# A change to a kernel

A Trainium2 kernel in Tile. Each change is traced through the code before it is run; then its result is given, and at the end why.

## The inputs

The reference program's inputs, by name, type and shape:

~~~text
x: float32 [2, 512, 64, 64]
L0_conv_W_q: float32 [512, 512]
L0_conv_b_q: float32 [512]
L0_conv_W_kv: float32 [512, 1024]
L0_conv_b_kv: float32 [1024]
L0_conv_temperature: float32 [8, 1, 1]
L0_conv_query_embedding: float32 [8, 1, 64]
L0_conv_learnable_tokens: float32 [8, 64, 9]
L0_conv_learnable_bias: float32 [8, 1, 9]
L0_conv_W_sr: float32 [512, 512]
L0_conv_b_sr: float32 [512]
L0_conv_ln_g: float32 [512]
L0_conv_ln_b: float32 [512]
L0_conv_W_proj: float32 [512, 512]
L0_conv_b_proj: float32 [512]
L1_conv_w_q: float32 [512, 512]
L1_conv_w_off1: float32 [64]
L1_conv_b_off1: float32 [64]
L1_conv_w_off2: float32 [2, 64]
L1_conv_w_kv: float32 [1024, 512]
L1_conv_w_out: float32 [512, 512]
L1_conv_b_out: float32 [512]
L2_conv_w1: float32 [32, 512]
L2_conv_b1: float32 [32]
L2_conv_w2: float32 [512, 32]
L2_conv_b2: float32 [512]
L3_conv_Wq: float32 [512, 512]
L3_conv_Wk: float32 [512, 512]
L3_conv_Wv: float32 [512, 512]
L3_conv_Wo: float32 [512, 512]
L3_conv_proj: float32 [256, 64]
~~~

## The kernel

This version passes the check below. Parts that the changes do not touch are left out, as marked.

~~~python
from contextlib import ExitStack
from itertools import chain, cycle, islice
import concourse.bass as bass
import concourse.tile as tile
from concourse import mybir
from concourse._compat import with_exitstack
F32 = mybir.dt.float32
I32 = mybir.dt.int32
AF = mybir.ActivationFunctionType
ALU = mybir.AluOpType
AX = mybir.AxisListType
PSUM = bass.MemoryType.PSUM
P = 128
C = 512
KC = C // P
W = 64
N = W * W
TB = 512
NB = N // TB
NT = TB // P
# ... lines 21 to 25 left out
(C_ID, C_GRP, C_MEAN, C_ONE, C_E2, C_TAP, C_Y, C_X, C_MH, C_ROW, C_TAPW, C_E32, C_SR,
# ... lines 27 to 37 left out
def in_turn(*gens):
    gens = list(gens)
    while gens:
        gens = [g for g in gens if next(g, gens) is not gens]
class General:
    risk = None
    def __init__(self, tc, cst, vec):
        self.tc, self.nc = tc, tc.nc
        self.cst, self.vec = cst, vec
        self.ident = cst[:, C_ID:C_ID + P]
# ... lines 48 to 52 left out
    def group_stats(self, X, sp, pp, mv=None):
        nc = self.nc
        if mv is None:
# ... lines 56 to 61 left out
        ps = pp.tile([P, TB], F32, name="mm")
# ... lines 63 to 69 left out
        ps = pp.tile([P, TB], F32, name="mm")
# ... lines 71 to 73 left out
        nc.gpsimd.tensor_tensor(rstd, var, self.mhalf[:, :KC], ALU.pow)
# ... lines 75 to 78 left out
    def shift_bias(self, dst, w, nmean, pp, add=None):
        nc = self.nc
        oc_n = dst.shape[1]
        ps = pp.tile([P, TB], F32, name="mm")
# ... lines 83 to 86 left out
        if add is None:
# ... lines 88 to 92 left out
        ps = pp.tile([P, TB], F32, name="mm")
# ... lines 94 to 97 left out
    def project(self, ps, w, X, blk):
        for kc in range(KC):
            self.nc.tensor.matmul(ps, w[:, kc, :], X[:, kc, blk * TB:(blk + 1) * TB],
                                  start=(kc == 0), stop=(kc == KC - 1))
    def head_norm(self, out, raw, sq, sp, pp):
        nc = self.nc
        n = raw.free_size() // P
        ps = pp.tile([P, TB], F32, name="mm")
# ... lines 106 to 110 left out
        nc.gpsimd.tensor_tensor(rn[:, :2 * n], rn[:, :2 * n], self.mhalf[:, :2 * n], ALU.pow)
        re = sp.tile([P, 2 * NT, HD], F32, name="hn_re", bufs=1)
        nc.vector.tensor_copy(re[:, :2 * n], bcast(rn[:, :2 * n], 2, HD))
        ps = pp.tile([P, TB], F32, name="mm")
        for t in range(n):
            nc.tensor.transpose(ps[:, t * P:(t + 1) * P],
                                re[:, 2 * t:2 * t + 2].rearrange("p h c -> p (h c)"), self.ident)
# ... lines 118 to 127 left out
    def weighted(self, psO, prob, vals, h, sp, pp):
        nc = self.nc
        pTs = []
        for k2 in range(2):
            pT = sp.tile([P, TB], F32, name="pT", bufs=2)
            pTs.append(pT)
            ps = pp.tile([P, TB], F32, name="mm")
            for t in range(NT):
                nc.tensor.transpose(ps[:, t * P:(t + 1) * P], prob[:, t, k2 * P:(k2 + 1) * P],
                                    self.ident)
            if k2:
                nc.vector.tensor_copy(pT, ps)
            else:
                nc.scalar.copy(pT, ps)
# ... lines 142 to 144 left out
    def layer0(self, X, Y, sp_scale, tokT, d):
        tc, nc, vec = self.tc, self.nc, self.vec
        with tc.tile_pool(name="l0", bufs=1) as sp:
            xs = sp.tile([P, KC, NK], F32, name="xs")
            with tc.tile_pool(name="l0a", bufs=1) as wp, \
# ... lines 150 to 152 left out
                nmean, rstd, _ = self.group_stats(X, sp, pp)
                self.pooled_tokens(X, xs, w, nmean, rstd, wp, pp)
            with tc.tile_pool(name="l0b", bufs=2) as wp, \
# ... lines 156 to 165 left out
                for i, (_, attend) in enumerate(steps):
                    ahead = [steps[i + 1][0]()] if i + 1 < len(steps) else []
                    in_turn(attend(), *ahead)
# ... lines 169 to 184 left out
    def pooled_tokens(self, X, xs, w, nmean, rstd, wp, pp):
# ... lines 186 to 189 left out
        for blk in range(NB):
            for oc in range(KC):
                ps = pp.tile([P, TB], F32, name="mm")
                self.project(ps, w[:, :, oc * P:(oc + 1) * P], X, blk)
# ... lines 194 to 202 left out
        ps = pp.tile([P, TB], F32, name="mm")
# ... lines 204 to 209 left out
        ps = pp.tile([P, TB], F32, name="mm")
# ... lines 211 to 216 left out
        nc.gpsimd.tensor_tensor(rs, rs, self.mhalf[:, :2], ALU.pow)
        ps = pp.tile([P, TB], F32, name="mm")
        for t in range(2):
            nc.tensor.matmul(ps[:, t * P:(t + 1) * P], rs[:, t:t + 1].to_broadcast([P, P]),
                             self.ident, start=True, stop=True)
# ... lines 222 to 225 left out
    def local_chunk(self, X, Y, cc, xs, nmean, rstd, sp_scale, tokT, taps, d, wp, pps, pp, ppo):
# ... lines 227 to 229 left out
        def setup():
            w3 = wp.tile([P, 3, KC, P], F32, name="w3")
            for i, src in enumerate((d["W_q"][:, c0:c0 + P], d["W_kv"][:, c0:c0 + P],
# ... lines 233 to 258 left out
            for t in range(2):
                nc.tensor.transpose(ps[:, t * P:(t + 1) * P], vraw[:, t * P:(t + 1) * P],
                                    self.ident)
# ... lines 262 to 276 left out
        def projected(i, blk):
            ps = pp.tile([P, TB], F32, name="mm")
            self.project(ps, own["w3"][:, i], X, blk)
# ... lines 280 to 284 left out
        def keys(blk):
            kx = wp.tile([P, 10, W + 2], F32, name="kx", bufs=3)
            vx = wp.tile([P, 10, W + 2], F32, name="vx", bufs=3)
            halo[blk] = kx, vx
# ... lines 289 to 291 left out
            self.project(ps, own["w3"][:, 2], X, blk)
# ... lines 293 to 295 left out
            self.head_norm(kx[:, 1:9, 1:W + 1], raw, sq, wp, pp)
            for i, t in enumerate((kx, vx)):
# ... lines 298 to 307 left out
        def prepare(blk):
# ... lines 309 to 313 left out
            kx = halo[blk][0]
# ... lines 315 to 328 left out
            for k in range(9):
                dy, dx = divmod(k, 3)
                pr = wp.tile([P, TB], F32, name="prod", bufs=3)
                nc.vector.tensor_tensor(
                    pr.rearrange("p (y x) -> p y x", x=W),
                    qs.rearrange("p (y x) -> p y x", x=W),
                    kx[:, dy:dy + 8, dx:dx + W], ALU.mult)
# ... lines 336 to 340 left out
            nc.scalar.copy(loc, ps[:18, :])
            ps = pp.tile([P, TB], F32, name="mm")
            for t in range(NT):
                nc.tensor.transpose(ps[:, t * 18:(t + 1) * 18], loc[:, t * P:(t + 1) * P],
                                    self.ident[:18, :18])
            locT = wp.tile([P, NT, 18], F32, name="locT")
            nc.scalar.copy(locT, ps[:, :NT * 18].rearrange("p (t k) -> p t k", k=18))
            made[blk] = qs, lt, locT
            yield
        def attend(blk):
            qs, lt, locT = made.pop(blk)
# ... lines 352 to 379 left out
            for t in range(NT):
                nc.tensor.transpose(ps[:18, t * P:(t + 1) * P], locT[:, t, :], self.ident)
# ... lines 382 to 399 left out
    def layer1(self, X, Y, d):
# ... lines 401 to 405 left out
        with tc.tile_pool(name="l1", bufs=1) as sp:
# ... lines 407 to 411 left out
            with tc.tile_pool(name="l1f", bufs=1) as fp:
                feats = fp.tile([P, KC, NK], F32, name="feats")
                with tc.tile_pool(name="l1a", bufs=1) as wp, \
# ... lines 415 to 418 left out
                    nmean, rstd, _ = self.group_stats(X, sp, pp)
# ... lines 420 to 423 left out
                with tc.tile_pool(name="l1q", bufs=4, space=PSUM) as pp:
# ... lines 425 to 431 left out
                    for t in range(2):
# ... lines 433 to 436 left out
                        nc.scalar.copy(vals[:, t, :], ps)
            nc.vector.tensor_scalar(bq, bq, HD ** -0.5, None, ALU.mult)
            with tc.tile_pool(name="l1b", bufs=2) as wp, \
# ... lines 440 to 442 left out
                for blk in range(NB):
                    att = wp.tile([P, KC, TB], F32, name="att")
                    for cc in range(KC):
                        ps = pp.tile([P, TB], F32, name="mm")
                        self.project(ps, wq[:, :, cc * P:(cc + 1) * P], X, blk)
# ... lines 448 to 466 left out
                        nc.scalar.copy(att[:, cc, :], psO)
                    self.add_projected(X, wo, att, blk, pp, vec[:, V_BOUT:V_BOUT + KC])
    def add_projected(self, X, w, att, blk, pp, bias=None):
        nc = self.nc
        for oc in range(KC):
# ... lines 472 to 476 left out
            if bias is None:
# ... lines 478 to 557 left out
        ps = pp.tile([P, TB], F32, name="mm")
# ... lines 559 to 563 left out
        ps = pp.tile([P, TB], F32, name="mm")
# ... lines 565 to 593 left out
    def spread_max(self, out, in_, axis):
# ... lines 595 to 602 left out
        nc.scalar.copy(e_out, e_in)
    def pool_chunk(self, X, Y, cc, c0, d0, wts, sp, ppa):
# ... lines 605 to 609 left out
        for j in range(1, 7):
# ... lines 611 to 624 left out
            nc.vector.tensor_scalar(dg, self.ident, wts[:, j, cc:cc + 1], None, ALU.mult)
            p2 = Y[:, 2 + j % 2, :]
            for b in range(NB):
                if j == 1:
                    acc = ppa.tile([P, TB], F32, name="acc")
                    accs.append(acc)
# ... lines 631 to 635 left out
    def layer3(self, X, Y, d, dst, after_keys):
        tc, nc, vec = self.tc, self.nc, self.vec
        load = lambda w, name: nc.sync.dma_start(w, d[name].rearrange("(kc p) o -> p kc o", p=P))
        with tc.tile_pool(name="l3", bufs=1) as sp:
# ... lines 640 to 646 left out
            with tc.tile_pool(name="l3w", bufs=2) as ww:
# ... lines 648 to 651 left out
                with tc.tile_pool(name="l3a", bufs=1) as wp:
                    diag = wp.tile([P, N // P, NH], F32, name="diag")
                    with tc.tile_pool(name="l3p", bufs=2, space=PSUM) as pps, \
                            tc.tile_pool(name="l3q", bufs=4, space=PSUM) as pp:
                        nmean, rstd, _ = self.group_stats(X, sp, pp)
# ... lines 657 to 670 left out
    def feature_keys(self, X, Y, wk, nmean, rstd, proj, e2h, diag, wp, pps, pp):
# ... lines 672 to 676 left out
        for blk in range(NB):
            for cc in range(KC):
                ps = pp.tile([P, TB], F32, name="mm")
                self.project(ps, wk[:, :, cc * P:(cc + 1) * P], X, blk)
# ... lines 681 to 690 left out
        ps = pp.tile([P, TB], F32, name="mm")
        nc.tensor.transpose(ps[:NH, :P], t8, self.ident)
        m8 = wp.tile([NH, 1], F32, name="m8")
        nc.vector.tensor_reduce(m8, ps[:NH, :P], AX.X, ALU.max)
        ps = pp.tile([P, TB], F32, name="mm")
        nc.tensor.matmul(ps[:, :NH], m8.to_broadcast([NH, P]), self.ident[:NH, :NH], start=True,
# ... lines 697 to 703 left out
        ps = pp.tile([P, TB], F32, name="mm")
# ... lines 705 to 708 left out
    def context(self, X, Y, wv, nmean, rstd, proj, diag, ctxm, ksum, wp, pps, pp):
# ... lines 710 to 741 left out
        for g in range(NH):
            ps = pp.tile([P, TB], F32, name="mm")
            for m in range(2):
                nc.tensor.transpose(ps[:, m * HD:(m + 1) * HD], acc[:HD, g, m * P:(m + 1) * P],
                                    self.ident[:HD, :HD])
            nc.scalar.copy(ctxm[:, :, g, :], ps[:, :P].rearrange("p (m c) -> p m c", m=2))
        for i in range(0, NH, 2):
# ... lines 749 to 752 left out
            nc.scalar.copy(ksum[:, i:i + 2, :], ps.rearrange("p (h m) -> p h m", h=2))
    def feature_queries(self, X, wq, wo, nmean, rstd, proj, e2h, ctxm, ksum, dst, wp, pps, pp, ppo):
# ... lines 755 to 758 left out
        for blk in range(NB):
            att = wp.tile([P, KC, TB], F32, name="att", bufs=1)
            for cc in range(KC):
                ps = pp.tile([P, TB], F32, name="mm")
                self.project(ps, wq[:, :, cc * P:(cc + 1) * P], X, blk)
# ... lines 764 to 788 left out
                nc.scalar.copy(att[:, cc, :], psO)
# ... lines 790 to 811 left out
class Net(General):
# ... lines 813 to 824 left out
        ps = pp.tile([P, TB], F32, name="mm")
# ... lines 826 to 831 left out
    def layer1(self, X, Y, d):
        tc, nc, vec = self.tc, self.nc, self.vec
        with tc.tile_pool(name="l1", bufs=1) as sp:
# ... lines 835 to 840 left out
            with tc.tile_pool(name="l1a", bufs=1) as wp, \
# ... lines 842 to 845 left out
                nmean, rstd, _ = self.group_stats(X, sp, pp, self.mv)
# ... lines 847 to 851 left out
            with tc.tile_pool(name="l1c", bufs=1) as late:
# ... lines 853 to 868 left out
                with tc.tile_pool(name="l1b", bufs=2) as wp, \
# ... lines 870 to 877 left out
                    for i in range(len(steps) + 2):
# ... lines 879 to 882 left out
                        if 1 <= i <= len(steps):
                            blk, cc = steps[i - 1]
                            self.attended(Y[:, cc, blk * TB:(blk + 1) * TB], probs.pop(i - 1),
# ... lines 886 to 895 left out
    def query_and_sample(self, X, Y, wq, bq, ycoord, hatx, feats, top, wp, pp, ppk):
# ... lines 897 to 902 left out
        def query(blk):
            for cc in range(KC):
                ps = pp.tile([P, TB], F32, name="mm")
                self.project(ps, wq[:, :, cc * P:(cc + 1) * P], X, blk)
# ... lines 907 to 911 left out
        for blk in range(NB):
            if blk + 1 < NB:
                query(blk + 1)
            for t in range(blk * NT, (blk + 1) * NT):
# ... lines 916 to 924 left out
                for cc in range(KC):
                    nc.tensor.transpose(ps[:, cc * P:(cc + 1) * P], Y[:, cc, t * P:(t + 1) * P],
                                        self.ident)
                q = wp.tile([P, C], F32, name="q_tok", bufs=2)
                nc.scalar.copy(q, ps)
# ... lines 930 to 938 left out
    def layer2(self, X, Y, d):
        self.ahead = ExitStack()
        self.w3 = self.ahead.enter_context(self.tc.tile_pool(name="l3w", bufs=2))
# ... lines 942 to 949 left out
    def pool_chunk(self, X, Y, cc, c0, d0, wts, sp, ppa):
# ... lines 951 to 955 left out
        def add(w, src, j):
            dg = sp.tile([P, P], F32, name="dg", bufs=3)
            nc.scalar.activation(dg, self.ident, AF.Copy, scale=w)
# ... lines 959 to 982 left out
        sums = sp.tile([P, 2, NB], F32, name="pool_sums", bufs=2)
        shift = sp.tile([P, 1], F32, name="pool_shift", bufs=2)
        for b in range(NB):
            xx = x2[:, b * TB:(b + 1) * TB]
            nc.scalar.activation(xx, accs[b], AF.Identity, bias=d0[:, cc:cc + 1],
                                 accum_out=sums[:, 0, b:b + 1])
            if b == 0:
                nc.scalar.mul(shift, sums[:, 0, 0:1], -1.0 / TB)
            junk = sp.tile([P, TB], F32, name="pool_sq", bufs=2)
            nc.scalar.activation(junk, xx, AF.Square, bias=shift, accum_out=sums[:, 1, b:b + 1])
        total = sp.tile([P, 2], F32, name="pool_total", bufs=2)
        nc.vector.tensor_reduce(total, sums, AX.X, ALU.add)
# ... lines 995 to 1006 left out
        ps = pp.tile([P, TB], F32, name="mm")
# ... lines 1008 to 1016 left out
    def exponentials(self, q, keys, wp, pp):
        nc = self.nc
        prob = [[wp.tile([P, TB], F32, name="prob", bufs=8) for _ in range(2)] for _ in range(2)]
        for j in range(2):
            pS = [pp.tile([P, TB], F32, name="mm") for _ in range(2)]
# ... lines 1022 to 1026 left out
        total = [wp.tile([P, TB], F32, name="total", bufs=4) for _ in range(2)]
# ... lines 1028 to 1045 left out
    def layer3(self, X, Y, d, dst, after_keys):
        tc, nc, vec = self.tc, self.nc, self.vec
        with tc.tile_pool(name="l3", bufs=1) as sp:
# ... lines 1049 to 1056 left out
            ends = sp.tile([P, 2, P], F32, name="ends")
            row2 = sp.tile([P, P], F32, name="row2")
            nc.sync.dma_start(row2, d["row2"])
            with tc.tile_pool(name="l3b", bufs=2) as wp:
                queries = Queries(self, X, proj, e2h, ctxm, ksum, ends, wp)
# ... lines 1062 to 1067 left out
                with tc.tile_pool(name="l3f", bufs=1) as fp, \
# ... lines 1069 to 1072 left out
        self.ahead.close()
    def projected_squares(self, X, w, bias, blk, out, sqs, wp, pp):
        nc = self.nc
        for cc in range(KC):
            ps = pp.tile([P, TB], F32, name="mm")
            self.project(ps, w[:, :, cc * P:(cc + 1) * P], X, blk)
# ... lines 1079 to 1082 left out
            sqs.append(sq)
            yield
    def half_norm_columns(self, sqs, e2h, wp, pp):
        nc = self.nc
        ps = pp.tile([P, TB], F32, name="mm")
        for cc in range(KC):
            nc.tensor.matmul(ps[32 * cc:32 * cc + 32, :], e2h, sqs[cc], start=True, stop=True)
        rows = sqs[0]
        nc.scalar.copy(rows, ps)
        yield
        ps = pp.tile([P, TB], F32, name="mm")
        for t in range(NT):
            nc.tensor.transpose(ps[:, t * P:(t + 1) * P], rows[:, t * P:(t + 1) * P], self.ident)
        yield ps.rearrange("p (t c r) -> p t c r", t=NT, r=32)[:, :, :, :2]
        yield
    def token_scores(self, k, proj, pp):
        nc = self.nc
        pS = [[], []]
        for i in range(2):
            for h in range(2):
                pS[h].append(pp.tile([P, 2, NK], F32, name="mm"))
# ... lines 1104 to 1110 left out
    def key_context(self, X, Y, d, nmean, rstd, mv, row2, queries, kp, wp, pp):
# ... lines 1112 to 1126 left out
        def prepare(blk):
# ... lines 1128 to 1133 left out
            norms = self.half_norm_columns(sqs, e2h, wp, pp)
            for t in range(NT):
                if t:
                    cols = next(norms)
# ... lines 1138 to 1152 left out
        def contract(blk):
            ks, ed, va = made.pop(blk)
            kf = {}
            for cc in range(KC):
                pS = self.token_scores(ks[:, cc], proj, pp)
                for h in range(2):
# ... lines 1159 to 1173 left out
                    else:
                        for part in halves:
                            nc.gpsimd.tensor_tensor(a, a, part, ALU.add)
# ... lines 1177 to 1193 left out
    def contexts(self, top, acc, asum, vmean, row2, queries, kp, pp):
# ... lines 1195 to 1197 left out
        ps = pp.tile([P, TB], F32, name="mm")
        nc.tensor.transpose(ps[:NH, :P], t8, self.ident)
# ... lines 1200 to 1202 left out
        ps = pp.tile([P, TB], F32, name="mm")
        nc.tensor.matmul(ps[:, :NH], m8.to_broadcast([NH, P]), self.ident[:NH, :NH], start=True,
# ... lines 1205 to 1213 left out
        for j in range(2):
            ps = pp.tile([P, TB], F32, name="mm")
            for cc in range(KC):
                nc.tensor.transpose(ps[:, cc * P:(cc + 1) * P], acc[:, cc, j * P:(j + 1) * P],
                                    self.ident)
# ... lines 1219 to 1228 left out
        ends = queries.ends
        for i, src in enumerate((ctxm, bcast(ksum, 3, HD))):
# ... lines 1231 to 1234 left out
            for cc in range(KC):
                lo = 32 * cc if i else 32 * ((cc + 1) % KC)
                q = slice(lo, lo + 32)
                mine = self.cst[q, C_ROW:C_ROW + P] if i else row2[q, :]
                nc.vector.scalar_tensor_tensor(ends[q, i, :], ps[q, cc * P:(cc + 1) * P], 1e-4,
                                               mine, ALU.mult, ALU.mult)
        yield
    def risky(self, sp, limit):
        nc = self.nc
        with self.tc.tile_pool(name="risk", bufs=1, space=PSUM) as pp:
# ... lines 1245 to 1247 left out
            nc.tensor.transpose(ps[:1, :P], top, self.ident)
# ... lines 1249 to 1253 left out
class Queries:
    def __init__(self, net, X, proj, e2h, ctxm, ksum, ends, wp):
        self.net, self.nc, self.X, self.proj, self.e2h = net, net.nc, X, proj, e2h
        self.ctxm, self.ksum, self.ends, self.wp = ctxm, ksum, ends, wp
# ... lines 1258 to 1260 left out
        self.wide = new([P, NT, P], "wide")
        self.nc.gpsimd.memset(self.wide, 0.0)
# ... lines 1263 to 1278 left out
    def prepare(self, blk, pp):
        nc, net, tops, lost, wide = self.nc, self.net, self.tops, self.lost, self.wide
        qs, sqs = self.wp.tile([P, KC, TB], F32, name="k"), []
        ts = slice(blk * NT, (blk + 1) * NT)
        for _ in net.projected_squares(self.X, self.wq, self.bq, blk, qs, sqs, self.wp, pp):
# ... lines 1284 to 1292 left out
        norms = net.half_norm_columns(sqs, self.e2h, self.wp, pp)
        next(norms)
        yield
        cols = next(norms)
# ... lines 1297 to 1299 left out
        w = wide.rearrange("p t (c r) -> p t c r", r=32)
        nc.scalar.activation(w[:, :, :, :2], src, AF.Exp)
        nc.scalar.copy(w[:, :, 1:, 2:4], w[:, :, :3, :2])
        nc.scalar.copy(w[:, :, 0, 2:4], w[:, :, 3, :2])
        yield
        ps = pp.tile([P, TB], F32, name="mm")
        for t in range(NT):
            nc.tensor.transpose(ps[:, t * P:(t + 1) * P], wide[:, t, :], net.ident)
        rows = self.wp.tile([P, TB], F32, name="lost_rows")
        nc.scalar.copy(rows, ps)
        self.made[blk] = qs, rows
        yield
    def attend(self, blk, ratio, dst, fp, pp, ppo, ppd):
        nc, X, ends, ctxm, ksum = self.nc, self.X, self.ends, self.ctxm, self.ksum
        qs, rows = self.made.pop(blk)
        made_f, sums = {}, {}
        for i in range(KC + 1):
            if i < KC:
                made_f[i] = f = self.features(qs[:, i], fp, pp)
                sums[i] = [fp.tile([P, TB], F32, name="qf_sum", bufs=2) for h in range(2)]
                for h, t in enumerate(sums[i]):
# ... lines 1321 to 1324 left out
            if i:
                cc = i - 1
                f = made_f.pop(cc)
# ... lines 1328 to 1330 left out
                for ch in heads:
                    for i2, ps in ((1, psD), (0, psO)):
                        lo = 32 * cc if i2 else 32 * ((cc + 1) % KC)
                        nc.tensor.matmul(ps[ch, :], ends[lo:lo + 4, i2, ch], rows[lo:lo + 4, :],
                                         start=True, stop=False)
                for j in range(2):
                    for h, ch in enumerate(heads):
                        nc.tensor.matmul(psO[ch, :], ctxm[:, j, 2 * cc + h, :], f[h][j],
                                         start=False, stop=(j == 1))
                for h, ch in enumerate(heads):
                    g = 2 * cc + h
                    nc.tensor.matmul(psD[ch, :], ksum[:, 0, g:g + 1].to_broadcast([P, HD]),
                                     sums[cc][h], start=False, stop=True)
# ... lines 1344 to 1355 left out
    def features(self, q, wp, pp):
        nc, proj = self.nc, self.proj
        f = [[wp.tile([P, TB], F32, name="qf", bufs=8) for _ in range(2)] for _ in range(2)]
        for j in range(2):
            pS = [pp.tile([P, TB], F32, name="mm") for _ in range(2)]
# ... lines 1361 to 1367 left out
class Lent:
    def __init__(self, ap):
        self.ap, self.at = ap, 0
    def take(self, shape):
# ... lines 1372 to 1378 left out
        return a.rearrange(f"p ({' '.join(names)}) -> p {' '.join(names)}",
                           **dict(zip(names, shape[1:])))
    def ring(self, shape, n):
        return cycle([self.take(shape) for _ in range(n)]).__next__
class Local:
    UT = 2 * TB
    UY = UT // W
    UN = N // UT
    def __init__(self, net, X, Y, sp_scale, d, wp, yp, pp, ppt, pps):
        self.net, self.nc, self.vec, self.cst = net, net.nc, net.vec, net.cst
        self.X, self.sp_scale, self.d = X, sp_scale, d
        self.wp, self.pp, self.ppt, self.pps = wp, pp, ppt, pps
# ... lines 1391 to 1396 left out
        self.kx, self.vx = (whole.take([P, R, R]) for _ in range(2))
# ... lines 1398 to 1401 left out
        self.prods = [whole.take([P, self.UT])] + [new([P, self.UT], f"prod{i}") for i in range(2)]
        self.tok = whole.take([P, KC, 32])
        late = new([P, 12 * TB + 3 * TB], "late")
        part = Lent(late)
        self.prob = part.ring([P, TB], 4)
        self.att = part.ring([P, self.UT], 2)
        self.els = part.ring([P, TB], 2)
        self.recips = part.ring([P, TB], 2)
        self.lts = part.ring([P, TB], 3)
        self.first = Lent(late[:, :12 * TB])
        self.gelus = Lent(late[:, 12 * TB:]).ring([P, TB], 3)
        self.raw_w = [w.rearrange("p (kc o) -> p kc o", kc=KC)
                      for w in (weighed, flat[:, 6144:8192])]
        self.w_sr = qs[:, :KC * C].rearrange("p (kc o) -> p kc o", kc=KC)
        self.fold = flat[:, :6144].rearrange("p (i kc o) -> p i kc o", i=3, kc=KC)
        self.kp = new([P, KC, NK], "kp")
        self.vp = new([P, 2, C], "vp")
        self.qn = new([P, self.UT], "qn")
        self.w3 = new([P, 3, KC, P], "w3")
        self.sq = [new([P, TB], f"sq{i}") for i in range(4)]
        self.tapb = new([P, 9, P], "tapb")
        self.half = new([P, 32], "mhalf32")
        self.wide = new([P, NT, P], "wide")
        self.qb = new([P, KC], "qe_scaled")
        self.bias = {i: new([P, KC], "b_" + i) for i in "qkv"}
        self.raw = {"k": self.kraw, "q": self.qn}
        self.w, self.lt, self.el, self.out = {}, {}, {}, {}
        load = lambda w, src: nc.sync.dma_start(w, src.rearrange("(kc p) o -> p kc o", p=P))
        load(self.w_sr, d["W_sr"])
        for i, src in enumerate((d["W_q"], d["W_kv"][:, :C], d["W_kv"][:, C:])):
            load(self.fold[:, i], src)
        for i in range(2):
            load(self.raw_w[i], d["W_kv"][:, i * C:(i + 1) * C])
        nc.sync.dma_start(self.tapb, d["tapb"])
        nc.sync.dma_start(self.tok, d["tok32"])
        nc.vector.memset(self.half, -0.5)
        nc.gpsimd.memset(self.wide, 0.0)
        nc.vector.tensor_tensor(self.qb, self.vec[:, V_QE:V_QE + KC], sp_scale, ALU.mult)
    def bank(self):
        return self.pp.tile([P, TB], F32, name="mm")
    def frame(self, t):
        self.nc.gpsimd.memset(t[:, :, 0:W + 2:W + 1], 0.0)
        self.nc.gpsimd.memset(t[:, 0:W + 2:W + 1, 1:W + 1], 0.0)
    def run(self):
        self.nmean, self.rstd, _ = self.net.group_stats(self.X, self.wp, self.pp)
        xs = self.pooled_tokens()
        heads = self.pooled_heads(xs)
        units = KC * self.UN
        unit = lambda u: u if 0 <= u < units else None
        self.pending = []
# ... lines 1452 to 1458 stand in the diff
                stages.append(self.weigh(before))
            if ahead is not None:
                stages.append(self.tap_products(ahead))
            if u is not None:
# ... lines 1463 to 1473 stand in the diff
        in_turn(self.output(KC - 1))
    def pooled_tokens(self):
        net, nc, w = self.net, self.nc, self.w_sr
        xs = self.first.take([P, KC, NK])
        hs = self.first.ring([P, 8, 16], 3)
        net.scale_rows(w, self.rstd)
        bias = self.wp.tile([P, KC], F32, name="b_sr")
        net.shift_bias(bias, w, self.nmean, self.pp, self.vec[:, V_BSR:V_BSR + KC])
        for blk in range(NB):
            for oc in range(KC):
                ps = self.bank()
                net.project(ps, w[:, :, oc * P:(oc + 1) * P], self.X, blk)
                g, h = self.gelus(), hs()
                nc.scalar.activation(g, ps, AF.Gelu, bias=bias[:, oc:oc + 1])
                nc.vector.tensor_reduce(h, g.rearrange("p (y b x) -> p y b x", b=16, x=4),
                                        AX.X, ALU.add)
                dst = xs[:, oc, blk * 32:(blk + 1) * 32]
                nc.vector.tensor_reduce(dst.rearrange("p (a b) -> p a b", b=16),
                                        h.rearrange("p (a y) b -> p a b y", y=4), AX.X, ALU.add)
            if 1 <= blk <= 3:
                i = blk - 1
                w3 = self.fold[:, i]
                net.scale_rows(w3, self.rstd)
                at = (V_BQ, V_BK, V_BK + KC)[i]
                net.shift_bias(self.bias["qkv"[i]], w3, self.nmean, self.pp,
                               self.vec[:, at:at + KC])
                nc.sync.dma_start(self.wd[i], w3)
        self.frame(self.kx)
        return xs
    def pooled_heads(self, xs):
        net, nc, vec, first = self.net, self.nc, self.vec, self.first
        nc.vector.tensor_scalar(xs, xs, 1.0 / 16, None, ALU.mult)
        yield
        ps = self.bank()
        for kc in range(KC):
            nc.tensor.matmul(ps[:, :NK], net.mean, xs[:, kc, :], start=(kc == 0),
                             stop=(kc == KC - 1))
        nc.vector.tensor_tensor(xs, xs, bcast(ps[:, :NK], 1, KC), ALU.subtract)
        sq = first.take([P, KC, NK])
        nc.scalar.activation(sq, xs, AF.Square)
        yield
        yield
        ps = self.bank()
        for t in range(2):
            for kc in range(KC):
                nc.tensor.matmul(ps[:, t:t + 1], sq[:, kc, t * P:(t + 1) * P], net.mean[:, 0:1],
                                 start=(kc == 0), stop=(kc == KC - 1))
        rs = self.wp.tile([P, 2], F32, name="ln_rs")
        nc.vector.tensor_scalar(rs, ps[:, :2], 1e-5, None, ALU.add)
        nc.gpsimd.tensor_tensor(rs, rs, net.mhalf[:, :2], ALU.pow)
        yield
        yield
        ps = self.bank()
        for t in range(2):
            nc.tensor.matmul(ps[:, t * P:(t + 1) * P], rs[:, t:t + 1].to_broadcast([P, P]),
                             net.ident, start=True, stop=True)
# ... lines 1530 to 1535 left out
        sums = first.take([P, NK])
        raws = [first.take([P, NK]) for _ in range(KC)]
        sqs = [first.take([P, NK]) for _ in range(KC)]
        yield
        for cc in range(KC):
            bk = vec[:, V_BK + cc:V_BK + cc + 1]
            ps = self.bank()
            for kc in range(KC):
                nc.tensor.matmul(ps[:, :NK], self.raw_w[0][:, kc, cc * P:(cc + 1) * P],
                                 xs[:, kc, :], start=(kc == 0), stop=(kc == KC - 1))
            nc.scalar.activation(raws[cc], ps[:, :NK], AF.Identity, bias=bk)
            nc.scalar.activation(sqs[cc], ps[:, :NK], AF.Square, bias=bk)
            yield
        ps = self.bank()
        for cc in range(KC):
            nc.tensor.matmul(ps[32 * cc:32 * cc + 32, :NK], self.cst[:, C_E32:C_E32 + 32], sqs[cc],
                             start=True, stop=True)
        nc.scalar.copy(sums, ps[:, :NK])
        yield
        for t in range(2):
            ps = self.bank()
            for kc in range(KC):
                nc.tensor.matmul(ps, xs[:, kc, t * P:(t + 1) * P], self.raw_w[1][:, kc, :],
                                 start=(kc == 0), stop=False)
            nc.tensor.matmul(ps, net.one[0:1, :], bv, start=False, stop=True)
            nc.vector.tensor_copy(self.vp[:, t, :], ps)
            yield
        ps = self.bank()
        for t in range(2):
            nc.tensor.transpose(ps[:, t * P:(t + 1) * P], sums[:, t * P:(t + 1) * P], net.ident)
        n = self.wp.tile([P, 2, KC, 2], F32, name="kp_norms")
        nc.vector.tensor_scalar(
            n, ps[:, :NK].rearrange("p (t c r) -> p t c r", t=2, c=KC)[:, :, :, :2], 1e-24, None,
            ALU.max)
        rn = first.take([P, 2, KC, 32])
        nc.vector.memset(rn, 0.0)
        nc.gpsimd.tensor_tensor(rn[:, :, :, :2], n, self.half[:, :16].rearrange(
            "p (t c h) -> p t c h", t=2, c=KC), ALU.pow)
        yield
        yield
        ps = self.bank()
        for t in range(2):
            nc.tensor.transpose(ps[:, t * P:(t + 1) * P], rn[:, t].rearrange("p c r -> p (c r)"),
                                net.ident)
        nc.scalar.copy(sums, ps[:, :NK])
        yield
        for cc in range(KC):
            ps = self.bank()
            nc.tensor.matmul(ps[:, :NK], self.cst[32 * cc:32 * cc + 2, C_ROW:C_ROW + P],
                             sums[32 * cc:32 * cc + 2, :], start=True, stop=True)
            nc.vector.tensor_tensor(self.kp[:, cc, :], raws[cc], ps[:, :NK], ALU.mult)
        net.local_bound(self.sp_scale, self.wp, self.pp)
# ... lines 1588 to 1597 stand in the diff
        toks = ([self.prods[0], self.prods[1], self.prods[2], self.qs[(units - 2) % 3]] if c4 % 2
                else [self.kraw, self.qn,
                      self.w3[:, :2].rearrange("p i k o -> p (i k o)"), self.qs[(units - 3) % 3]])
        for kc in range(KC):
            nc.sync.dma_start(toks[kc], self.yd[:, kc, c4 * 1024:(c4 + 1) * 1024])
        xx = self.X[:, c4].rearrange("p (r t) -> p r t", r=8)
        st = self.wp.tile([P, NB, 6], F32, name="gn_st", bufs=2)
        if c4 < KC - 1:
            yield
            yield
        for r in range(0, 8, 2):
            banks = [self.bank() for _ in range(2)]
            for kc in range(KC):
                for i, ps in enumerate(banks):
                    nc.tensor.matmul(ps, toks[kc].rearrange("p (i r) -> p r i", r=8)[:, r + i, :],
                                     self.sq[kc], start=(kc == 0), stop=(kc == KC - 1))
                if kc % 2:
                    yield
            for i, ps in enumerate(banks):
                nc.gpsimd.tensor_tensor(xx[:, r + i], xx[:, r + i], self.pb, ALU.add)
                nc.vector.tensor_tensor(xx[:, r + i], xx[:, r + i], ps, ALU.add)
                nc.vector.bn_stats(st[:, r + i, :], xx[:, r + i])
        nc.vector.bn_aggr(net.mv[:, c4, :], st.rearrange("p b s -> p (b s)"))
        yield
    def fetch(self, which, cc):
        i = "qkv".index(which)
        self.w[which] = self.w3[:, (1, 0, 2)[i]]
        self.nc.sync.dma_start(self.w[which], self.wd[i, :, :, cc * P:(cc + 1) * P])
    def last(self, u):
        return u % self.UN == self.UN - 1 and u < (KC - 1) * self.UN
    def projected(self, which, blk):
# ... lines 1629 to 1635 stand in the diff
                return
            b = self.bias[which][:, u // self.UN:][:, :1]
            ps = self.projected(which, u % self.UN * 2 + j)
            part = self.raw[which][:, j * TB:(j + 1) * TB]
            nc.scalar.activation(part, ps, AF.Identity, bias=b)
            sq = self.sq[len(streams)]
            nc.scalar.activation(sq, ps, AF.Square, bias=b)
            streams.append((which, u, j, part, sq))
# ... lines 1644 to 1727 stand in the diff
        ps = self.bank()
        for j in range(2):
            for g in range(2):
                q = 2 * j + g
                nc.tensor.matmul(ps[32 * q:32 * q + 32, :], self.tok[:, cc, :],
                                 qn[:, j * TB:(j + 1) * TB], start=True, stop=True)
        lt = self.lts()
        nc.scalar.activation(lt, ps, AF.Identity, bias=self.vec[:, V_LBR + cc:V_LBR + cc + 1])
        self.lt[u] = lt
        nc.scalar.activation(self.qs[u % 3], qn, AF.Identity, bias=self.qb[:, cc:cc + 1],
                             scale=self.sp_scale[:, cc:cc + 1])
    def value(self, u, j):
        ps = self.projected("v", u % self.UN * 2 + j)
        y = 1 + u % self.UN * self.UY + j * self.UY // 2
        self.nc.scalar.activation(self.vx[:, y:y + self.UY // 2, 1:W + 1],
                                  ps.rearrange("p (y x) -> p y x", x=W), AF.Identity,
                                  bias=self.bias["v"][:, u // self.UN:][:, :1])
    def tap_products(self, u):
        qs = self.pps.tile([P, self.UT], F32, name="qs")
        for j in range(2):
            part = slice(j * TB, (j + 1) * TB)
            self.nc.scalar.copy(qs[:, part], self.qs[u % 3][:, part])
        qs = qs.rearrange("p (y x) -> p y x", x=W)
        y = u % self.UN * self.UY
        for k in range(9):
            dy, dx = divmod(k, 3)
            self.nc.vector.tensor_tensor(
                self.prods[k % 3].rearrange("p (y x) -> p y x", x=W), qs,
                self.kx[:, y + dy:y + dy + self.UY, dx:dx + W], ALU.mult)
            yield
    def tap_sums(self, u):
        nc = self.nc
        ps = self.ppt.tile([P, TB], F32, name="tap")
        def sums(k):
            for j in range(2):
                q = 2 * j + k % 2
                nc.tensor.matmul(ps[32 * q:32 * q + 32, :],
                                 self.cst[:, C_TAPW + 8 - k:C_TAPW + 40 - k],
                                 self.prods[k % 3][:, j * TB:(j + 1) * TB], start=(k < 2),
                                 stop=(k > 6))
        yield
        yield
        for k in range(0, 8, 2):
            sums(k)
            sums(k + 1)
            yield
            if k < 6:
                yield
        sums(8)
        el = self.els()
        nc.scalar.activation(el, ps, AF.Exp)
        self.el[u] = el
        yield
    def attend(self, u):
        nc = self.nc
        cc = u // self.UN
        qs, el = self.qs[u % 3], self.el[u]
        out = self.att()
        prob, R = {}, []
        self.out[u] = out, R
        heads = [slice(h * HD, (h + 1) * HD) for h in range(2)]
        def exponentials(j, k2):
            pS = [self.bank() for _ in range(2)]
            for h, c in enumerate(heads):
                nc.tensor.matmul(pS[h], self.kp[c, cc, k2 * P:(k2 + 1) * P],
                                 qs[c, j * TB:(j + 1) * TB], start=True, stop=True)
            prob[j, k2] = [self.prob() for _ in range(2)]
            for h in range(2):
                nc.scalar.activation(prob[j, k2][h], pS[h], AF.Exp)
        def values(j):
            psO = self.bank()
            for k2 in range(2):
                for h, c in enumerate(heads):
                    nc.tensor.matmul(psO[c, :], self.vp[:, k2, cc * P + h * HD:][:, :HD],
                                     prob[j, k2][h], start=(k2 == 0), stop=(k2 == 1))
            nc.scalar.copy(out[:, j * TB:(j + 1) * TB], psO)
            for h in range(2):
                nc.gpsimd.tensor_tensor(prob[j, 1][h], prob[j, 0][h], prob[j, 1][h], ALU.add)
        def sums(j):
            psD = self.bank()
            for h, c in enumerate(heads):
                nc.tensor.matmul(psD[c, :], self.net.one[:, :HD], prob[j, 1][h], start=True,
                                 stop=False)
            b = slice(j * HD, (j + 1) * HD)
            for h, c in enumerate(heads):
                nc.tensor.matmul(psD[c, :], self.cst[b, C_SD + h * HD:C_SD + (h + 1) * HD],
                                 el[b, :], start=False, stop=True)
            return psD
        def ends(j, psD):
            r = self.recips()
            for i in range(2):
                part = slice(i * TB // 2, (i + 1) * TB // 2)
                nc.vector.reciprocal(r[:, part], psD[:, part])
            o = out[:, j * TB:(j + 1) * TB]
            nc.gpsimd.tensor_tensor(o, o, r, ALU.mult)
            R.append(r)
        exponentials(0, 0)
        yield
        exponentials(0, 1)
        yield
        values(0)
# ... lines 1829 to 1844 stand in the diff
        cc, y0 = u // self.UN, u % self.UN * self.UY
        out, R = self.out.pop(u)
        el, lt = self.el.pop(u), self.lt.pop(u)
        yield
        ps = self.bank()
        for j in range(2):
            for g in range(2):
                q = 2 * j + g
                nc.tensor.matmul(ps[32 * q:32 * q + 32, :], self.cst[:, C_SR:C_SR + 32], R[j],
                                 start=True, stop=True)
        nc.vector.tensor_tensor(el, el, ps, ALU.mult)
        nc.vector.tensor_tensor(el, el, lt, ALU.add)
        yield
        for k in range(0, 9, 2):
            banks = {}
            for kk in range(k, min(k + 2, 9)):
                for j in range(2):
                    q = 2 * j + kk % 2
                    banks[kk, j] = ps = self.bank()
                    nc.tensor.matmul(ps, self.tapb[32 * q:32 * q + 18, kk, :],
                                     el[32 * q:32 * q + 18, :], start=True, stop=True)
            for (kk, j), ps in banks.items():
                dy, dx = divmod(kk, 3)
                dst = self.weighed[kk % 2]
                y = y0 + dy + j * self.UY // 2
                nc.vector.tensor_tensor(
                    dst[:, j * TB:(j + 1) * TB].rearrange("p (y x) -> p y x", x=W),
                    self.vx[:, y:y + self.UY // 2, dx:dx + W],
                    ps.rearrange("p (y x) -> p y x", x=W), ALU.mult)
                o = out[:, j * TB:(j + 1) * TB]
                nc.gpsimd.tensor_tensor(o, o, dst[:, j * TB:(j + 1) * TB], ALU.add)
            yield
            if k < 6:
                yield
        lo = u % self.UN * self.UT
        nc.sync.dma_start(self.yd[:, cc, lo:lo + self.UT], out)
        yield
@with_exitstack
def tile_net(ctx: ExitStack, tc: tile.TileContext, d, out, layers=4, batches=2, limit=LIMIT):
    nc = tc.nc
    cp = ctx.enter_context(tc.tile_pool(name="const", bufs=1))
    cst = cp.tile([P, C_N], F32, name="cst")
    nc.sync.dma_start(cst, d["cst"])
    vec = cp.tile([P, V_N], F32, name="vec")
    nc.sync.dma_start(vec, d["vec"])
    tokT = cp.tile([P, KC, 18], F32, name="tokT")
    nc.sync.dma_start(tokT, d["tok"])
    sp_scale = General(tc, cst, vec).softplus(cp)
    net = Net(tc, cst, vec)
    net.mv = cp.tile([P, KC, 2], F32, name="channels_mv")
    net.risk, net.risks = cp.tile([P, RISKS], F32, name="risk"), 0
# ... lines 1896 to 1924 left out
def arrays_of(i):
# ... lines 1926 to 1928 left out
    cst = np.zeros((P, C_N), f)
# ... lines 1930 to 1939 left out
    cst[:, C_ROW:C_ROW + P] = p[:, None] % 32 == p[None, :] // HD
    cst[:HD, C_TAPW + 8] = 1
    cst[HD:, C_TAPW + 17] = 1
    cst[:, C_E32:C_E32 + 2] = p[:, None] // HD == np.arange(2)
# ... lines 1944 to 2008 left out
~~~

## The check

Each version is built for the chip and then run in the instruction-level simulator with its race detector on. The run must end, and the outputs must be finite and agree with the reference within bounds. A version can fail by a data race, a semaphore race, a deadlock, NaN or inf, wrong values, a read of memory that it has not written, or a refusal by the build. The simulator fills memory that was never written with NaN and refuses most reads of bytes that still belong to an earlier tile. Tile gives a tile its slot at its first write; tiles of one tag take their slots in the order in which the code first writes them, while other ready work may be reordered; a deadlock over slots is found when the kernel is built.

## Change 1, to the kernel above

~~~diff
--- before.py
+++ after.py
@@ -1452,7 +1452,7 @@
         for i in "qkv":
             self.fetch(i, 0)
         for i in range(-4, units + 1):
-            k, q, v, ahead, u, before = (unit(i + n) for n in (4, 3, 1, 1, 0, -1))
+            k, q, ahead, u, before = (unit(i + n) for n in (4, 3, 1, 0, -1))
             streams = []
             stages = [self.norms(streams)]
             if before is not None:
@@ -1463,11 +1463,11 @@
                 stages.append(self.attend(u))
             if ahead is not None:
                 stages.append(self.tap_sums(ahead))
-            stages.append(self.projections(k, q, u, v, streams))
+            stages.append(self.projections(k, q, ahead, streams))
             if i < -2:
                 stages.append(islice(heads, 12 if i == -4 else None))
             if i == units - 3:
-                self.fetch_output()
+                stages.append(self.fetch_output())
             if i > units - 3:
                 stages.append(self.output(i - units + 2))
             in_turn(*stages)
@@ -1588,10 +1588,13 @@
         self.frame(self.vx)
         yield
     def fetch_output(self):
+        for _ in range(3):
+            yield
         for kc in range(KC):
             self.nc.sync.dma_start(self.sq[kc], self.d["W_proj"][kc * P:(kc + 1) * P, :])
         self.pb = self.kp[:, :2, :].rearrange("p c n -> p (c n)")
         self.nc.sync.dma_start(self.pb, self.d["pb_rows"])
+        yield
     def output(self, c4):
         nc, net = self.nc, self.net
         units = KC * self.UN
@@ -1629,7 +1632,7 @@
         ps = self.bank()
         self.net.project(ps, self.w[which], self.X, blk)
         return ps
-    def projections(self, uk, uq, uv, uv_next, streams):
+    def projections(self, uk, uq, uv, streams):
         nc = self.nc
         def project(u, which, j):
             if u is None:
@@ -1644,84 +1647,64 @@
             if j and self.last(u):
                 self.fetch(which, u // self.UN + 1)
         last = KC * self.UN - 1
-        yield
-        if uv is not None and uv < last - 1:
-            self.value(uv, 1)
-            if self.last(uv):
-                self.fetch("v", uv // self.UN + 1)
-        yield
-        if uv == last - 2:
-            for u in (last - 1, last):
-                for j in range(2):
-                    self.value(u, j)
-                    yield
-            return
-        project(uk, "k", 0)
-        yield
-        project(uk, "k", 1)
-        yield
-        project(uq, "q", 0)
-        yield
-        project(uq, "q", 1)
-        yield
-        yield
-        yield
-        yield
-        if uv_next is not None and uv_next < last - 1:
-            self.value(uv_next, 0)
-        yield
+        values = [(uv, 0), (uv, 1)] if uv is not None and uv < last - 1 else []
+        if uv == last - 1:
+            values = [(u, j) for u in (uv, last) for j in range(2)]
+        for step in range(10):
+            if step >= 6:
+                project((uk, uq)[step // 2 - 3], "kq"[step // 2 - 3], step % 2)
+            if step % 3 == 0 and values:
+                u, j = values.pop(0)
+                self.value(u, j)
+                if j and self.last(u):
+                    self.fetch("v", u // self.UN + 1)
+            yield
     def norms(self, streams):
         nc, wp = self.nc, self.wp
-        before = self.pending
-        if before:
-            ps = self.bank()
-            for t in range(NT):
-                nc.tensor.transpose(ps[:, t * P:(t + 1) * P], self.wide[:, t, :], self.net.ident)
-            rows = wp.tile([P, TB], F32, name="n_rows")
-            nc.scalar.copy(rows, ps)
-        yield
-        if before:
-            banks = [self.bank() for _ in before]
-            for s, ps in enumerate(banks):
-                nc.tensor.matmul(ps, self.cst[32 * s:32 * s + 2, C_ROW:C_ROW + P],
-                                 rows[32 * s:32 * s + 2, :], start=True, stop=True)
-            for (which, u, j, part, _), ps in zip(before, banks):
-                out = part
-                if which == "k":
-                    y = 1 + u % self.UN * self.UY + j * self.UY // 2
-                    out = self.kx[:, y:y + self.UY // 2, 1:W + 1]
-                    part, ps = (a.rearrange("p (y x) -> p y x", x=W) for a in (part, ps))
-                nc.vector.tensor_tensor(out, part, ps, ALU.mult)
-        yield
-        if before and before[-1][0] == "q":
+        before, self.pending = self.pending, streams
+        if not before:
+            return
+        yield
+        ps = self.bank()
+        for s in range(4):
+            nc.tensor.matmul(ps[32 * s:32 * s + 32, :], self.cst[:, C_E32:C_E32 + 32],
+                             before[s % len(before)][4], start=True, stop=True)
+        rows = wp.tile([P, TB], F32, name="n_rows")
+        nc.scalar.copy(rows, ps)
+        yield
+        ps = self.bank()
+        for t in range(NT):
+            nc.tensor.transpose(ps[:, t * P:(t + 1) * P], rows[:, t * P:(t + 1) * P],
+                                self.net.ident)
+        n = wp.tile([P, NT, 4, 2], F32, name="norms")
+        nc.vector.tensor_scalar(n, ps.rearrange("p (t s r) -> p t s r", t=NT, s=4)[:, :, :, :2],
+                                1e-24, None, ALU.max)
+        yield
+        nc.gpsimd.tensor_tensor(
+            self.wide.rearrange("p t (s r) -> p t s r", s=4)[:, :, :, :2], n,
+            self.half.rearrange("p (t s h) -> p t s h", t=NT, s=4), ALU.pow)
+        yield
+        yield
+        ps = self.bank()
+        for t in range(NT):
+            nc.tensor.transpose(ps[:, t * P:(t + 1) * P], self.wide[:, t, :], self.net.ident)
+        rows = wp.tile([P, TB], F32, name="n_rows")
+        nc.scalar.copy(rows, ps)
+        yield
+        banks = [self.bank() for _ in before]
+        for s, ps in enumerate(banks):
+            nc.tensor.matmul(ps, self.cst[32 * s:32 * s + 2, C_ROW:C_ROW + P],
+                             rows[32 * s:32 * s + 2, :], start=True, stop=True)
+        for (which, u, j, part, _), ps in zip(before, banks):
+            out = part
+            if which == "k":
+                y = 1 + u % self.UN * self.UY + j * self.UY // 2
+                out = self.kx[:, y:y + self.UY // 2, 1:W + 1]
+                part, ps = (a.rearrange("p (y x) -> p y x", x=W) for a in (part, ps))
+            nc.vector.tensor_tensor(out, part, ps, ALU.mult)
+        yield
+        if before[-1][0] == "q":
             self.learned(before[-1][1])
-        yield
-        yield
-        yield
-        yield
-        if streams:
-            ps = self.bank()
-            for s in range(4):
-                nc.tensor.matmul(ps[32 * s:32 * s + 32, :], self.cst[:, C_E32:C_E32 + 32],
-                                 streams[s % len(streams)][4], start=True, stop=True)
-            rows = wp.tile([P, TB], F32, name="n_rows")
-            nc.scalar.copy(rows, ps)
-        yield
-        if streams:
-            ps = self.bank()
-            for t in range(NT):
-                nc.tensor.transpose(ps[:, t * P:(t + 1) * P], rows[:, t * P:(t + 1) * P],
-                                    self.net.ident)
-        yield
-        if streams:
-            n = wp.tile([P, NT, 4, 2], F32, name="norms")
-            nc.vector.tensor_scalar(
-                n, ps.rearrange("p (t s r) -> p t s r", t=NT, s=4)[:, :, :, :2], 1e-24, None,
-                ALU.max)
-            nc.gpsimd.tensor_tensor(
-                self.wide.rearrange("p t (s r) -> p t s r", s=4)[:, :, :, :2], n,
-                self.half.rearrange("p (t s h) -> p t s h", t=NT, s=4), ALU.pow)
-        self.pending = streams
         yield
     def learned(self, u):
         nc, cc, qn = self.nc, u // self.UN, self.raw["q"]
@@ -1829,16 +1812,13 @@
         yield
         exponentials(1, 0)
         yield
-        n = sums(0)
+        ends(0, sums(0))
         exponentials(1, 1)
         yield
-        ends(0, n)
         values(1)
         yield
         yield
-        n = sums(1)
-        yield
-        ends(1, n)
+        ends(1, sums(1))
         yield
     def weigh(self, u):
         nc = self.nc
~~~

### Trace

1. Hunks in order.
 - `run`: the separate `v` index goes; `projections` takes `ahead` (i+1); `fetch_output()` becomes a stage.
 - `fetch_output`: three yields come before the DMAs into `sq[0..3]` and `kp[:, :2]`, one yield after.
 - `projections`: ten steps. `value` runs at steps 0, 3 (6, 9); k and q projections run at 6..9. It touches `vx`, `raw`, `sq`, `w3`.
 - `norms`: the whole chain now works on the previous trip's streams, with tags `n_rows` and `norms`, plus `wide` and the "mm" banks.
 - `attend`: `ends` follows `sums` at once; it touches the `recips` ring and one bank.

2. Constants: UT = 1024, UN = 4, UY = 16, units = 16, and i runs from -4 to 16. `in_turn` advances the stages in list order, norms first. Call the rounds r1, r2 and so on.

3. Stream handover. `before, self.pending = self.pending, streams` runs in r1 of norms, and `projections` later appends to that same list object. Trip -4: before is [], so norms returns, but pending is already set. Streams are k0 only (two entries). Trip -3: before = k0. Middle trip 5: before = k8 and q7, four entries. Trip 12 streams: k = unit(16) = None, q = 15, two entries. Trip 13: before = q15. Trip 14: before is empty. `before[s % len(before)]` never divides by zero because of the return.

4. Are `sq`, `kraw` and `qn` overwritten before norms has read them? Norms: r2 reads `sq` in the `C_E32` matmuls, r3 transposes and makes `n`, r4 does the gpsimd power, r5 is idle, r6 transposes `wide`, r7 multiplies `part`, r8 runs `learned`. Projections: step 6 is r7 (k,0), then r8 (k,1), r9 (q,0), r10 (q,1). The k,0 write to `kraw` comes in r7 behind the norms stage of r7. The q writes come in r9, after `learned` has read `qn` in r8. `sq[0]` is first rewritten in r7, five rounds after its read. The expression `(uk, uq)[step // 2 - 3]` gives 0,0,1,1 and `step % 2` gives 0,1,0,1. Closed by the stage order.

5. Does `kx` hold what the taps read? Trip i multiplies k unit i+3, and taps read unit i+1. With m = (i+1)%4, the taps read rows 16m..16m+17. Row 16m+17 belongs to unit i+2, finished on trip i-1, or for m=3 is the border row. Writes go to unit m+2: m=0 reads 0..17, writes 33..48; m=1 reads 16..33, writes 49..64; m=2 reads 32..49, writes 1..16 of the next chunk; m=3 reads 48..65, writes 17..32. Nothing overlaps. First use: trip -1 needs k0 and k1, multiplied on trips -3 and -2, and `qs[0]` from `learned(0)` on trip -2.

6. Rings touched by `learned(i+2)` in r8. `qs[(i+2)%3]` is the slot of unit i-1, whose `attend` ended a trip ago; `attend(i)` and `tap_products(i+1)` use the other two. `lts` has 3 slots, so lt(i+2) falls on lt(i-1). `weigh(i-1)` reads it in `tensor_tensor(el, el, lt, ALU.add)` in r2, before r8. Closed.

7. Values. Trip i now writes both halves of `vx` for unit i+1, in r1 and r4, while `weigh(i-1)` reads until r10. With m = (i-1)%4 the pairs are the same as in step 5, one unit spread by two: reads 0..17, 16..33, 32..49, 48..65 against writes 33..48, 49..64, 1..16, 17..32. Disjoint each time. The row below the unit comes from unit i, written on trip i-1, or for m=3 is the border row. Trip 12 writes unit 13. Trip 13 has uv = 14 = last-1 and writes 14 and 15 (rows 33..64) at steps 0, 3, 6, 9, while `weigh(12)` reads 0..17. Trip 14 has uv = 15 and writes none. All of 0..15 are covered.

8. Weights for v: `last(3)` on trip 2 fetches chunk 1 after `value(3, 1)`, and trip 3 uses it for unit 4. `last(14)` and `last(15)` are false. The first value is on trip -1. The heads end on trip -3 with `self.frame(self.vx)`, so the border and any overlaid weights are settled before then.

9. `fetch_output` on trip 13. Is `sq` still needed? Norms reads q15's squares from `sq[0]` and `sq[1]` in r2; the DMAs are written in r4. On trip 13 both uk and uq are None, so nothing writes `sq` afterwards. An unchanged early call would have come before that read; the three yields close it. `kp[:, :2]` covers chunks 0 and 1, while `attend(13..15)` reads chunk 3. `self.pb` is set before `output(0)` uses it on trip 14. The name is now a generator and is appended, so its body does run.

10. `output(0)` loads `kraw`, `qn`, `w3[:, :2]` and `qs[1]` on trip 14. `learned(15)` was on trip 13, units 14 and 15 use `qs[2]` and `qs[0]`, and v sits in `w3[:, 2]`. `output(1)` uses the prods and `qs[2]` on trip 15, after unit 14. No reader is cut off.

11. `attend`. Rounds: r3 `values(0)`, r4 exp(1,0), r5 `ends(0, sums(0))` then exp(1,1). The `prob` ring of 4 puts (1,1) on the slots of (0,1), whose last reader is `sums(0)`, written just before. `recips` has 2 slots: R[0] of unit i falls on R[0] of unit i-1, read by `weigh` in r2, before r5. R[1] is written in r8. `el(i+1)` lands in r10 behind `weigh`'s last read in the same round.

12. Could the slots lock? "mm" banks in norms are now drained within their own round, and `psD` no longer spans exp(1,1), so fewer banks are held across yields. `output` still holds two, and its matmuls need only earlier DMAs. The burst of four in norms can drain one by one, each product needing only its own bank. The pool size is in lines left out, but the demand shrinks. `n_rows` is written r2, read r3, written r6, read r7, so one slot suffices. The same holds for `norms`.

13. Legality. The gpsimd power reads `n` and `half` and writes `wide`, all SBUF; the Trainium skill's page "PSUM — Partial Sum Buffer" bars GpSimd from PSUM, and `n` is copied out by VectorE first. Each VectorE product has one PSUM input. Four `start=True` matmuls go to four different quadrants of one bank, which that page treats as independent zero regions. Shapes 4×4×2 = 32 match `half`.

14. Weighing. No fault was found. The riskiest new access is keeping `sq` across the trip boundary against the `W_proj` DMAs, closed by `for _ in range(3): yield`. Next comes the early `vx` write, closed by the disjoint rows. What remains is slot behaviour in the unprinted pool sizes. The forecast is a pass.

Verdict before the run: it passes the check (chance of passing: 88 in 100).

### Result

The version passed the check. It also gave the right result on a Trainium2 chip.

## Why change 1 passed

A near version produced NaN or inf:

~~~text
NonfiniteError: dt.float32@tap_4305_set:[[512, 128], [1, 512]]_acted has 4450 nonfinite elements, 6.7901611328125%
~~~

From that version to this one:

~~~diff
--- before.py
+++ after.py
@@ -1468,5 +1468,5 @@
                 stages.append(islice(heads, 12 if i == -4 else None))
             if i == units - 3:
-                self.fetch_output()
+                stages.append(self.fetch_output())
             if i > units - 3:
                 stages.append(self.output(i - units + 2))
@@ -1589,8 +1589,11 @@
         yield
     def fetch_output(self):
+        for _ in range(3):
+            yield
         for kc in range(KC):
             self.nc.sync.dma_start(self.sq[kc], self.d["W_proj"][kc * P:(kc + 1) * P, :])
         self.pb = self.kp[:, :2, :].rearrange("p c n -> p (c n)")
         self.nc.sync.dma_start(self.pb, self.d["pb_rows"])
+        yield
     def output(self, c4):
         nc, net = self.nc, self.net
~~~

The new `norms` reads a trip's squares one trip later, through `before, self.pending = self.pending, streams`. The squares of q unit 15 are written into `sq[0]` and `sq[1]` on trip 12. The `C_E32` matmuls read them in round 2 of trip 13, the trip on which `fetch_output` overwrites all four `sq` tiles with `W_proj` rows. Tile orders accesses by the order in which the code writes them, so the call's position decides which bytes the matmuls get. `for _ in range(3): yield`, inside a stage, puts the DMAs in round 4, behind that read. Nothing projects q or k on trip 13, so nothing writes `sq` after them.

The near version called `self.fetch_output()` while the stages were being built, before round 1. The norm sums for unit 15 were then sums of weights, which may be negative. A negative sum is clamped to 1e-24, the -0.5 power gives 1e12, and `qn` grows until an `Exp` likely overflows. The message fits: 4450 of the 65536 elements of a [128, 512] activation output are nonfinite. The name `tap_4305_set` points to `tap_sums`, whose PSUM tile is named "tap" and whose only printed activation is `nc.scalar.activation(el, ps, AF.Exp)`.

In the kernel before the change the early call was safe, because `norms` read `streams` within the trip that wrote them. The rule comes from the code's order.

The trace in hindsight. Step 9 decided it: it placed the q15 read in round 2, the DMAs in round 4, and said that an early call would come before the read, which the near version's run bears out. Recounted: the rounds of `norms`, the row ranges of `kx` and `vx`, the ring slots and the trips 12 to 15 all hold. Step 12 rested on left-out pool sizes; the successful build settles that doubt about slots. The simulator pass and the chip's right result settle steps 5 and 7 only as far as these runs show.

To carry over. When a software-pipelined stage is moved so that it reads its buffers one trip later, check every reuse of those buffers on the last trips. Include calls that run while the stage list is being built, since these come before every stage's first round.
